# A change to a kernel

A Trainium2 kernel in Tile for eight cores. Each change is traced through the code before it is run; then its result is given, and at the end why.

## The inputs

From the reference program:

~~~python
kernel_name = 'mk_adaln_d2_jaxref_r4_e69bd3'
~~~

The reference program's inputs, by name, type and shape, before any split over the cores:

~~~text
L0_attn_x: bfloat16 [16, 512, 256]
L0_attn_q_proj_weight: bfloat16 [256, 256]
L0_attn_k_proj_weight: bfloat16 [256, 256]
L0_attn_v_proj_weight: bfloat16 [256, 256]
L0_attn_o_proj_weight: bfloat16 [256, 256]
L0_ffn_fc1_A: bfloat16 [64, 256, 64]
L0_ffn_fc1_B: bfloat16 [64, 64, 1024]
L0_ffn_fc2_A: bfloat16 [64, 1024, 64]
L0_ffn_fc2_B: bfloat16 [64, 64, 256]
L0_ffn_fc1_logits: bfloat16 [64]
L0_ffn_fc2_logits: bfloat16 [64]
L0_c: bfloat16 [16, 256]
L0_wmod: bfloat16 [256, 1536]
L1_attn_w_attn: bfloat16 [256, 768]
L1_attn_w_proj: bfloat16 [256, 256]
L1_ffn_W: bfloat16 [256, 256]
L1_ffn_b: bfloat16 [256]
L1_ffn_lora_down: bfloat16 [4, 100]
L1_ffn_lora_up: bfloat16 [50, 4]
L1_ffn_down_aux: bfloat16 [100, 256]
L1_ffn_up_aux: bfloat16 [256, 50]
L1_c: bfloat16 [16, 256]
L1_wmod: bfloat16 [256, 1536]
~~~

## The kernel

This version passes the check below.

~~~python
import concourse.bass as bass
import concourse.tile as tile
from concourse import mybir
from concourse.kernels.custom_comms.mesh import tile_mesh_allgather_device
ALL = ("core_a", "core_b", "hbm")
F32 = mybir.dt.float32
BF16 = mybir.dt.bfloat16
ACTF = mybir.ActivationFunctionType
ALU = mybir.AluOpType
GROUPS = [list(range(8))]
def input_shard_spec():
    return {
        "L0_attn_x": (ALL, None, None),
        "L0_c": (ALL, None),
        "L1_c": (ALL, None),
        "L0_ffn_fc1_B": (None, None, ALL),
        "L0_ffn_fc2_A": (None, ALL, None),
    }
def kernel(tc, ins, outs):
    nc = tc.nc
    out = outs[0]
    PE, ACT, DVE, POOL, SP = nc.tensor, nc.scalar, nc.vector, nc.gpsimd, nc.sync
    with (
        tc.sbuf_pool(name="w", bufs=1) as wp,
        tc.sbuf_pool(name="t", bufs=2) as tp,
        tc.psum_pool(name="ps", bufs=2) as psp,
    ):
        def pm(shape, dt=F32):
            return psp.tile(shape, dt, name="m", tag="m", bufs=2)
        def psl(shape, dt=F32):
            return psp.tile(shape, dt, name="s", tag="s", bufs=2)
        def po(shape, dt=F32):
            return psp.tile(shape, dt, name="o", tag="o", bufs=1)
        ACT.preload_act_table_set("natural_log_exp_and_others")
        ident = wp.tile([128, 128], BF16, name="ident")
        POOL.memset(ident[:], 0.0)
        POOL.affine_select(out=ident[:], in_=ident[:], compare_op=ALU.not_equal, fill=1.0, base=0,
                           pattern=[[-1, 128]], channel_multiplier=1)
        ones = wp.tile([128, 128], BF16, name="ones")
        POOL.memset(ones[:], 1.0)
        keep = wp.tile([128, 128], BF16, name="keep")
        POOL.memset(keep[:], 1.0)
        POOL.affine_select(out=keep[:], in_=keep[:], compare_op=ALU.is_ge, fill=0.0, base=0,
                           pattern=[[1, 128]], channel_multiplier=-1)
        pi = wp.tile([128, 1], mybir.dt.int32, name="pi")
        POOL.iota(pi[:], pattern=[[0, 1]], base=0, channel_multiplier=1)
        pb = wp.tile([128, 1], mybir.dt.int32, name="pb")
        DVE.tensor_scalar(pb[:], pi[:], 4, 1, ALU.arith_shift_right, ALU.bitwise_and)
        par = wp.tile([128, 2], F32, name="par")
        DVE.tensor_copy(par[:, 1:2], pb[:])
        DVE.tensor_scalar(par[:, 0:1], par[:, 1:2], -1.0, 1.0, ALU.mult, ALU.add)
        bd = wp.tile([128, 8, 17], BF16, name="bd")
        POOL.memset(bd[:], 1.0)
        POOL.affine_select(out=bd[:], in_=bd[:], compare_op=ALU.is_ge, fill=0.0, base=0,
                           pattern=[[-16, 8], [0, 17]], channel_multiplier=1)
        POOL.affine_select(out=bd[:], in_=bd[:], compare_op=ALU.is_ge, fill=0.0, base=15,
                           pattern=[[16, 8], [0, 17]], channel_multiplier=-1)
        epsb = wp.tile([128, 1], F32, name="epsb")
        POOL.memset(epsb[:], 1e-5)
        b78 = wp.tile([128, 1], F32, name="b78")
        POOL.memset(b78[:], 78.0)
        X = wp.tile([128, 8, 256], BF16, name="X")
        xin = ins["L0_attn_x"][:, :, :].rearrange("b (t p) d -> p (b t) d", p=128)
        SP.dma_start(out=X[:, 0:4, :], in_=xin[:, 0:4, :])
        c4 = wp.tile([4, 256], BF16, name="c4")
        ACT.dma_start(out=c4[0:2, :], in_=ins["L0_c"][:, :])
        ACT.dma_start(out=c4[2:4, :], in_=ins["L1_c"][:, :])
        wmod = []
        for l in range(2):
            w = wp.tile([128, 2, 1536], BF16, name=f"wmod{l}")
            wmod.append(w)
        ACT.dma_start(out=wmod[0][:], in_=ins["L0_wmod"][:, :].rearrange("(k p) n -> p k n", p=128))
        SP.dma_start(out=X[:, 4:8, :], in_=xin[:, 4:8, :])
        def loadw(key, parts, n, eng):
            t = wp.tile([128, parts, n], BF16, name=key)
            eng.dma_start(out=t[:], in_=ins[key][:, :].rearrange("(k p) n -> p k n", p=128))
            return t
        wq = loadw("L0_attn_q_proj_weight", 2, 256, SP)
        wk = loadw("L0_attn_k_proj_weight", 2, 256, SP)
        wv = loadw("L0_attn_v_proj_weight", 2, 256, SP)
        lg = []
        for i, key in enumerate(("L0_ffn_fc1_logits", "L0_ffn_fc2_logits")):
            col = wp.tile([64, 1], BF16, name=f"lgc{i}")
            row = wp.tile([64, 64], BF16, name=f"lgr{i}")
            with nc.allow_non_contiguous_dma(reason="64 logits"):
                ACT.dma_start(out=col[:], in_=ins[key][:].rearrange("(p o) -> p o", o=1))
            ACT.dma_start(out=row[:], in_=ins[key][:].rearrange("(o p) -> o p", o=1).to_broadcast([64, 64]))
            lg.append((col, row))
        A1 = wp.tile([128, 2, 64, 64], BF16, name="A1", tag="big0")
        B1 = wp.tile([128, 32, 128], BF16, name="B1")
        A2 = wp.tile([128, 64, 64], BF16, name="A2")
        B2 = wp.tile([128, 32, 256], BF16, name="B2", tag="big1")
        a1 = ins["L0_ffn_fc1_A"][:, :, :].rearrange("k (h p) r -> p h k r", p=128)
        for h in range(2):
            SP.dma_start(out=A1[:, h], in_=a1[:, h])
        SP.dma_start(out=B1[:], in_=ins["L0_ffn_fc1_B"][:, :, :].rearrange("(c e) r f -> (e r) c f", e=2))
        SP.dma_start(out=A2[:], in_=ins["L0_ffn_fc2_A"][:, :, :].rearrange("k f r -> f k r"))
        SP.dma_start(out=B2[:], in_=ins["L0_ffn_fc2_B"][:, :, :].rearrange("(c e) r d -> (e r) c d", e=2))
        wo = loadw("L0_attn_o_proj_weight", 2, 256, ACT)
        wattn = loadw("L1_attn_w_attn", 2, 768, ACT)
        ACT.dma_start(out=wmod[1][:], in_=ins["L1_wmod"][:, :].rearrange("(k p) n -> p k n", p=128))
        wproj = loadw("L1_attn_w_proj", 2, 256, ACT)
        wf = loadw("L1_ffn_W", 2, 256, ACT)
        upx = wp.tile([128, 2, 51], BF16, name="upx")
        ACT.dma_start(out=upx[:, :, 0:50], in_=ins["L1_ffn_up_aux"][:, :].rearrange("(k p) n -> p k n", p=128))
        with nc.allow_non_contiguous_dma(reason="bias column"):
            ACT.dma_start(out=upx[:, :, 50:51], in_=ins["L1_ffn_b"][:].rearrange("(k p o) -> p k o", p=128, o=1))
        lup = wp.tile([50, 4], BF16, name="lup")
        ACT.dma_start(out=lup[:], in_=ins["L1_ffn_lora_up"][:, :])
        ldn = wp.tile([4, 100], BF16, name="ldn")
        ACT.dma_start(out=ldn[:], in_=ins["L1_ffn_lora_down"][:, :])
        dax = wp.tile([100, 256], BF16, name="dax")
        ACT.dma_start(out=dax[:], in_=ins["L1_ffn_down_aux"][:, :])
        cf = wp.tile([4, 256], F32, name="cf")
        DVE.tensor_scalar(cf[:], c4[:], -1.0, 80.0, ALU.mult, ALU.min)
        ce = wp.tile([4, 256], F32, name="ce")
        ACT.activation(ce[:], cf[:], ACTF.Exp)
        DVE.tensor_scalar(ce[:], ce[:], 1.0, None, ALU.add)
        DVE.reciprocal(ce[:], ce[:])
        csf = wp.tile([4, 256], F32, name="csf")
        DVE.tensor_tensor(csf[:], c4[:], ce[:], ALU.mult)
        cs = wp.tile([4, 2, 256], BF16, name="cs")
        DVE.tensor_copy(cs[:, 0, :], csf[:])
        DVE.tensor_tensor(cs[:, 1, :], csf[:], cs[:, 0, :], ALU.subtract)
        csT = wp.tile([128, 2, 2, 4], BF16, name="csT")
        pt = pm([128, 2, 2, 4], BF16)
        for s in range(2):
            for k in range(2):
                PE.transpose(pt[:, s, k, :], cs[:, s, k * 128:(k + 1) * 128], ident[0:4, 0:4])
        DVE.tensor_copy(csT[:], pt[:])
        mods = []
        for l in range(2):
            ps = pm([128, 12, 2])
            for n in range(12):
                for k in range(2):
                    for s in range(2):
                        PE.matmul(ps[:, n, :], wmod[l][:, k, n * 128:(n + 1) * 128], csT[:, s, k, 2 * l:2 * l + 2],
                                  start=(k == 0 and s == 0), stop=(k == 1 and s == 1))
            md = wp.tile([128, 12, 2], F32, name=f"mods{l}")
            DVE.tensor_copy(md[:], ps[:])
            for i in (1, 4):
                DVE.tensor_scalar(md[:, 2 * i:2 * i + 2, :], md[:, 2 * i:2 * i + 2, :], 1.0, None, ALU.add)
            for i in (2, 5):
                g = md[:, 2 * i:2 * i + 2, :]
                sg = wp.tile([128, 2, 2], F32, name=f"sg{l}{i}")
                DVE.tensor_scalar(sg[:], g, 0.0, 2.0, ALU.is_ge, ALU.mult)
                DVE.scalar_tensor_tensor(g, g, -1.0, g, ALU.mult, ALU.max)
                DVE.tensor_scalar(g, g, 0.25, None, ALU.max)
                DVE.scalar_tensor_tensor(g, sg[:], -1.0, g, ALU.add, ALU.mult)
            mods.append(md)
        def gate_bc(l, i, b, dst):
            ps = pm([128, 256])
            gb_ = tp.tile([128, 2, 128], BF16, name="gbt", tag="gbt")
            for h in range(2):
                DVE.tensor_scalar(gb_[:, h], ones[:], mods[l][:, 2 * i + h, b:b + 1], None, ALU.mult)
                PE.matmul(ps[:, h * 128:(h + 1) * 128], gb_[:, h], ident[:], start=True, stop=True)
            DVE.tensor_copy(dst, ps[:])
        def transposed(src, name):
            ps = pm([128, 2, 256], BF16)
            for oh in range(2):
                for ih in range(2):
                    PE.transpose(ps[:, ih, oh * 128:(oh + 1) * 128], src[:, oh, ih * 128:(ih + 1) * 128], ident[:])
            d = wp.tile([128, 2, 256], BF16, name=name)
            ACT.copy(d[:], ps[:])
            return d
        wqT = transposed(wq, "wqT")
        wkT = transposed(wk, "wkT")
        wvT = transposed(wv, "wvT")
        def layernorm_T(l, which, b, name):
            st = tp.tile([128, 4, 6], F32, name="st", tag="st")
            mv = tp.tile([128, 4, 2], F32, name="mv", tag="mv")
            for t in range(4):
                DVE.bn_stats(st[:, t, :], X[:, 4 * b + t, :])
                DVE.bn_aggr(mv[:, t, :], st[:, t, :])
            rs = tp.tile([128, 4], F32, name="rs", tag="rs")
            ACT.activation(rs[:], mv[:, :, 1], ACTF.Ln, bias=epsb[:])
            ACT.activation(rs[:], rs[:], ACTF.Exp, scale=-0.5)
            xn = tp.tile([128, 4, 256], BF16, name="xn", tag="xn")
            ps = pm([128, 2, 512], BF16)
            for t in range(4):
                DVE.tensor_scalar(xn[:, t, :], X[:, 4 * b + t, :], mv[:, t, 0:1], rs[:, t:t + 1], ALU.subtract, ALU.mult)
                for h in range(2):
                    PE.transpose(ps[:, h, t * 128:(t + 1) * 128], xn[:, t, h * 128:(h + 1) * 128], ident[:])
            hT = tp.tile([128, 2, 512], BF16, name=name, tag=name)
            for h in range(2):
                DVE.tensor_scalar(hT[:, h, :], ps[:, h, :], mods[l][:, 2 * (3 * which + 1) + h, b:b + 1],
                                  mods[l][:, 2 * (3 * which) + h, b:b + 1], ALU.mult, ALU.add)
            return hT
        mine = wp.tile([128, 512], BF16, name="mine")
        every = wp.tile([128, 8, 512], BF16, name="every")
        def expert_weights(i):
            col, row = lg[i]
            cf_ = wp.tile([64, 1], F32, name=f"cf{i}")
            DVE.tensor_copy(cf_[:], col[:])
            gt = wp.tile([64, 64], F32, name=f"gt{i}")
            DVE.tensor_scalar(gt[:], row[:], cf_[:], None, ALU.is_gt)
            eq = wp.tile([64, 64], F32, name=f"eq{i}")
            DVE.tensor_scalar(eq[:], row[:], cf_[:], None, ALU.is_equal)
            POOL.affine_select(out=eq[:], in_=eq[:], compare_op=ALU.is_gt, fill=0.0, base=0,
                               pattern=[[-1, 64]], channel_multiplier=1)
            rank = wp.tile([64, 1], F32, name=f"rank{i}")
            DVE.tensor_tensor(gt[:], gt[:], eq[:], ALU.add)
            DVE.reduce_sum(rank[:], gt[:], axis=mybir.AxisListType.X)
            mx = wp.tile([64, 1], F32, name=f"mx{i}")
            DVE.reduce_max(mx[:], row[:], axis=mybir.AxisListType.X)
            DVE.tensor_scalar(mx[:], mx[:], -1.0, None, ALU.mult)
            e = wp.tile([64, 1], F32, name=f"e{i}")
            ACT.activation(e[:], cf_[:], ACTF.Exp, bias=mx[:])
            DVE.tensor_scalar(rank[:], rank[:], 32.0, None, ALU.is_lt)
            DVE.tensor_tensor(e[:], e[:], rank[:], ALU.mult)
            onesf = wp.tile([64, 128], F32, name=f"onesf{i}")
            POOL.memset(onesf[:], 1.0)
            diag = wp.tile([64, 64], F32, name=f"diag{i}")
            DVE.tensor_scalar(diag[:], onesf[:, 0:64], e[:], None, ALU.mult)
            POOL.affine_select(out=diag[:], in_=diag[:], compare_op=ALU.is_equal, fill=0.0, base=0,
                               pattern=[[-1, 64]], channel_multiplier=1)
            ps = pm([128, 65])
            PE.matmul(ps[:, 0:64], onesf[:], diag[:], start=True, stop=True)
            PE.matmul(ps[:, 64:65], onesf[:], e[:], start=True, stop=True)
            rz = wp.tile([128, 1], F32, name=f"rz{i}")
            DVE.reciprocal(rz[:], ps[:, 64:65])
            wbc = wp.tile([128, 32], F32, name=f"wbc{i}")
            pv = ps[:, 0:64].rearrange("p (c e) -> p e c", e=2)
            for ee in range(2):
                sl = slice(64 * ee, 64 * ee + 64)
                DVE.tensor_scalar(wbc[sl, :], pv[sl, ee, :], rz[sl, :], None, ALU.mult)
            return wbc
        def compose1():
            wbc = expert_weights(0)
            acc = [psl([128, 2, 512]), None]
            for h in range(2):
                pass
            for g in range(8):
                at = tp.tile([128, 4, 2, 128], BF16, name="at", tag="at")
                for h in range(2):
                    ps = pm([128, 4, 128], BF16)
                    for c in range(4):
                        k = 2 * (4 * g + c)
                        PE.transpose(ps[:, c, :], A1[:, h, k:k + 2, :].rearrange("p k r -> p (k r)"), ident[:])
                    DVE.tensor_tensor(at[:, :, h, :], ps[:],
                                      wbc[:, 4 * g:4 * g + 4].unsqueeze(2).to_broadcast([128, 4, 128]), ALU.mult)
                for c in range(4):
                    for h in range(2):
                        PE.matmul(acc[0][:, h, 0:128], at[:, c, h, :], B1[:, 4 * g + c, :],
                                  start=(g == 0 and c == 0), stop=(g == 7 and c == 3))
            for h in range(2):
                ACT.copy(mine[:, h * 128:(h + 1) * 128], acc[0][:, h, 0:128])
        def compose2():
            wbc = expert_weights(1)
            acc = psl([128, 2, 512])
            for g in range(8):
                at = tp.tile([128, 4, 128], BF16, name="at2", tag="at2")
                ps = pm([128, 4, 128], BF16)
                for c in range(4):
                    k = 2 * (4 * g + c)
                    PE.transpose(ps[:, c, :], A2[:, k:k + 2, :].rearrange("p k r -> p (k r)"), ident[:])
                DVE.tensor_tensor(at[:], ps[:],
                                  wbc[:, 4 * g:4 * g + 4].unsqueeze(2).to_broadcast([128, 4, 128]), ALU.mult)
                for c in range(4):
                    PE.matmul(acc[:, 0, 0:256], at[:, c, :], B2[:, 4 * g + c, :],
                              start=(g == 0 and c == 0), stop=(g == 7 and c == 3))
            ACT.copy(mine[:, 256:512], acc[:, 0, 0:256])
        Y = [None, None]
        def qkv0(b):
            hT = layernorm_T(0, 0, b, "hT")
            qT = wp.tile([128, 2, 512], BF16, name=f"qT{b}")
            kT = wp.tile([128, 2, 2, 512], BF16, name=f"kT{b}")
            va = wp.tile([128, 4, 16, 17], BF16, name=f"va{b}")
            kh = wp.tile([128, 2, 2, 128], BF16, name=f"kh{b}")
            qa = wp.tile([128, 2, 512], BF16, name=f"qa{b}")
            POOL.memset(va[:, :, :, 16:17], 1.0)
            for j in range(2):
                ps = pm([128, 512])
                for k in range(2):
                    PE.matmul(ps[:], wqT[:, k, j * 128:(j + 1) * 128], hT[:, k, :], start=(k == 0), stop=(k == 1))
                ACT.copy(qT[:, j, :], ps[:])
                DVE.tensor_scalar(qa[:, j, :].bitcast(mybir.dt.uint16), qT[:, j, :].bitcast(mybir.dt.uint16), 0x7FFF, None,
                                  ALU.bitwise_and)
                ps = pm([128, 512])
                for k in range(2):
                    PE.matmul(ps[:], wkT[:, k, j * 128:(j + 1) * 128], hT[:, k, :], start=(k == 0), stop=(k == 1))
                kf = tp.tile([128, 512], BF16, name="kf", tag="kf")
                rg = tp.tile([128, 4], F32, name="rg", tag="rg")
                DVE.tensor_scalar(kf[:], ps[:], 1.0, None, ALU.mult, ALU.max, accum_out=rg[:, 0:1])
                DVE.tensor_reduce(rg[:, 1:2], kf[:], axis=mybir.AxisListType.X, op=ALU.min)
                DVE.tensor_scalar(rg[:, 2:3], rg[:, 0:1], rg[:, 1:2], 0.5, ALU.add, ALU.mult)
                DVE.tensor_scalar(rg[:, 3:4], rg[:, 1:2], rg[:, 0:1], 0.5, ALU.subtract, ALU.mult)
                for e in range(2):
                    DVE.tensor_scalar(kT[:, e, j, :], kf[:], rg[:, 2:3], par[:, e:e + 1], ALU.subtract, ALU.mult)
                    DVE.tensor_scalar(kh[:, e, j, :], ones[:], rg[:, 3:4], par[:, e:e + 1], ALU.mult, ALU.mult)
            for t2 in range(2):
                ps = pm([128, 2, 256])
                for t in range(2):
                    for k in range(2):
                        PE.matmul(ps[:, t, :], hT[:, k, (2 * t2 + t) * 128:(2 * t2 + t + 1) * 128], wvT[:, k, :],
                                  start=(k == 0), stop=(k == 1))
                DVE.tensor_copy(va[:, 2 * t2:2 * t2 + 2, :, 0:16], ps[:].rearrange("p t (h c) -> p t h c", c=16))
            return qT, qa, kT, kh, va
        OFF = (0, 512, 896, 1152)
        def attn0(b, qT, qa, kT, kh, va):
            y = wp.tile([128, 4, 256], BF16, name=f"y{b}")
            for j in range(2):
                O = po([128, 2, 512])
                Ov = O[:, :, 0:272].rearrange("p a (t h c) -> p a t h c", t=2, h=8)
                for pr in range(4):
                    e, gp = pr // 2, pr % 2
                    P = tp.tile([128, 2, 1280], BF16, name="P", tag="P", bufs=2)
                    heads = [(2 * gp + i) for i in range(2)]
                    for kbs in ((0,), (1,), (2, 3)):
                        S = psl([128, 2, 512])
                        w = 0
                        for kb in kbs:
                            n = 512 - 128 * kb
                            for i, g in enumerate(heads):
                                r = slice(32 * g, 32 * g + 32)
                                PE.matmul(S[:, i, w:w + n], kT[r, e, j, kb * 128:(kb + 1) * 128],
                                          qT[r, j, kb * 128:512], start=True, stop=False)
                                PE.matmul(S[:, i, w:w + n], kh[r, e, j, :], qa[r, j, kb * 128:512],
                                          start=False, stop=True)
                            w += n
                        o = OFF[kbs[0]]
                        ACT.activation(P[:, :, o:o + w], S[:, :, 0:w], ACTF.Exp, scale=0.25, bias=b78[:])
                        for kb in kbs:
                            POOL.affine_select(out=P[:, :, OFF[kb]:OFF[kb] + 128], in_=P[:, :, OFF[kb]:OFF[kb] + 128],
                                               compare_op=ALU.is_ge, fill=0.0, base=0,
                                               pattern=[[0, 2], [1, 128]], channel_multiplier=-1)
                    for i, g in enumerate(heads):
                        h = 2 * g + e
                        for t in range(4):
                            for kb in range(t + 1):
                                PE.matmul(Ov[:, t // 2, t % 2, h, :],
                                          P[:, i, OFF[kb] + (t - kb) * 128:OFF[kb] + (t - kb + 1) * 128],
                                          va[:, kb, 8 * j + h, :], start=(kb == 0), stop=(kb == t))
                for a in range(2):
                    rd = tp.tile([128, 2, 8], F32, name="rd", tag="rd")
                    DVE.reciprocal(rd[:], Ov[:, a, :, :, 16])
                    for t in range(2):
                        DVE.tensor_tensor(y[:, 2 * a + t, 128 * j:128 * j + 128].rearrange("p (h c) -> p h c", c=16),
                                          Ov[:, a, t, :, 0:16], rd[:, t, :].unsqueeze(2).to_broadcast([128, 8, 16]), ALU.mult)
            return y
        def project_residual(b, y, wT):
            ps = pm([128, 2, 512], BF16)
            for t in range(4):
                for h in range(2):
                    PE.transpose(ps[:, h, t * 128:(t + 1) * 128], y[:, t, h * 128:(h + 1) * 128], ident[:])
            yT = tp.tile([128, 2, 512], BF16, name="yT", tag="yT")
            ACT.copy(yT[:], ps[:])
            for t2 in range(2):
                po_ = pm([128, 2, 256])
                for t in range(2):
                    for k in range(2):
                        PE.matmul(po_[:, t, :], yT[:, k, (2 * t2 + t) * 128:(2 * t2 + t + 1) * 128], wT[:, k, :],
                                  start=(k == 0), stop=(k == 1))
                xs = X[:, 4 * b + 2 * t2:4 * b + 2 * t2 + 2, :]
                DVE.tensor_tensor(xs, xs, po_[:], ALU.add)
        qkv = [qkv0(b) for b in range(2)]
        compose1()
        compose2()
        with tc.high_priority():
            tile_mesh_allgather_device(tc, every[:], mine[:], "R p f -> S p R f", replica_groups=GROUPS)
        woT = []
        for b in range(2):
            wg = wp.tile([128, 2, 256], BF16, name=f"wog{b}")
            for h in range(2):
                POOL.tensor_scalar(wg[:, h, :], wo[:, h, :], mods[0][:, 4 + h, b:b + 1], None, ALU.mult)
            woT.append(transposed(wg, f"woT{b}"))
        for b in range(2):
            y = attn0(b, *qkv[b])
            project_residual(b, y, woT[b])
        w2g = []
        for b in range(2):
            gbc = wp.tile([128, 256], BF16, name=f"gbc{b}")
            gate_bc(0, 5, b, gbc[:])
            w2 = wp.tile([128, 8, 256], BF16, name=f"w2g{b}", tag=("B1","A2")[b])
            DVE.tensor_tensor(w2[:], every[:, :, 256:512], gbc[:].unsqueeze(1).to_broadcast([128, 8, 256]), ALU.mult)
            w2g.append(w2)
        for b in range(2):
            hT = layernorm_T(0, 1, b, "hT")
            h1 = tp.tile([128, 8, 512], BF16, name="h1", tag="h1")
            for f2 in range(4):
                ps = psl([128, 2, 512])
                for f in range(2):
                    for k in range(2):
                        PE.matmul(ps[:, f, :], every[:, 2 * f2 + f, k * 128:(k + 1) * 128], hT[:, k, :],
                                  start=(k == 0), stop=(k == 1))
                ACT.activation(h1[:, 2 * f2:2 * f2 + 2, :], ps[:], ACTF.Gelu_apprx_tanh)
            for t2 in range(2):
                ps = pm([128, 2, 256])
                for t in range(2):
                    for f in range(8):
                        PE.matmul(ps[:, t, :], h1[:, f, (2 * t2 + t) * 128:(2 * t2 + t + 1) * 128], w2g[b][:, f, :],
                                  start=(f == 0), stop=(f == 7))
                xs = X[:, 4 * b + 2 * t2:4 * b + 2 * t2 + 2, :]
                DVE.tensor_tensor(xs, xs, ps[:], ALU.add)
        wpg, wfT, bias = [], [], []
        ps = pm([4, 50], BF16)
        PE.transpose(ps[:], lup[:], ident[0:50, 0:50])
        lupT = wp.tile([4, 50], BF16, name="lupT")
        DVE.tensor_copy(lupT[:], ps[:])
        ps = pm([50, 100])
        PE.matmul(ps[:], lupT[:], ldn[:], start=True, stop=True)
        G = wp.tile([50, 100], BF16, name="G")
        DVE.tensor_copy(G[:], ps[:])
        for b in range(2):
            gbc = wp.tile([128, 256], BF16, name=f"gbp{b}")
            gate_bc(1, 2, b, gbc[:])
            w = wp.tile([128, 2, 256], BF16, name=f"wpg{b}")
            POOL.tensor_tensor(w[:], wproj[:], gbc[:].unsqueeze(1).to_broadcast([128, 2, 256]), ALU.mult)
            wpg.append(w)
            wg = wp.tile([128, 2, 256], BF16, name=f"wfg{b}")
            ug = wp.tile([128, 2, 51], BF16, name=f"ug{b}")
            for h in range(2):
                POOL.tensor_scalar(wg[:, h, :], wf[:, h, :], mods[1][:, 10 + h, b:b + 1], None, ALU.mult)
                POOL.tensor_scalar(ug[:, h, :], upx[:, h, :], mods[1][:, 10 + h, b:b + 1], None, ALU.mult)
            ps = pm([50, 256], BF16)
            for h in range(2):
                PE.transpose(ps[:, h * 128:(h + 1) * 128], ug[:, h, 0:50], ident[:])
            ugT = wp.tile([50, 256], BF16, name=f"ugT{b}")
            DVE.tensor_copy(ugT[:], ps[:])
            ps = pm([1, 256], BF16)
            for h in range(2):
                PE.transpose(ps[:, h * 128:(h + 1) * 128], ug[:, h, 50:51], ident[:])
            br = wp.tile([1, 256], BF16, name=f"br{b}")
            DVE.tensor_copy(br[:], ps[:])
            bias.append(br)
            ps = pm([100, 256])
            PE.matmul(ps[:], G[:], ugT[:], start=True, stop=True)
            H = wp.tile([100, 256], BF16, name=f"H{b}")
            DVE.tensor_copy(H[:], ps[:])
            ps = pm([128, 2, 256])
            for ih in range(2):
                for oh in range(2):
                    PE.matmul(ps[:, ih, oh * 128:(oh + 1) * 128], wg[:, oh, ih * 128:(ih + 1) * 128], ident[:],
                              start=True, stop=False)
                    PE.matmul(ps[:, ih, oh * 128:(oh + 1) * 128], dax[:, ih * 128:(ih + 1) * 128],
                              H[:, oh * 128:(oh + 1) * 128], start=False, stop=True)
            w = wp.tile([128, 2, 256], BF16, name=f"wfT{b}")
            DVE.tensor_copy(w[:], ps[:])
            wfT.append(w)
        onerow = wp.tile([1, 512], BF16, name="onerow")
        POOL.memset(onerow[:], 1.0)
        negone = wp.tile([128, 1], F32, name="negone")
        POOL.memset(negone[:], -1.0)
        def phi(dst, ps):
            n = ps.shape[-1]
            e = tp.tile([128, n], F32, name="phie", tag="phie")
            ACT.activation(e[:], ps, ACTF.Exp, bias=negone[:])
            DVE.scalar_tensor_tensor(dst, e[:], 1.0, ps, ALU.min, ALU.max)
        def qkv1(b):
            hT = layernorm_T(1, 0, b, "hT")
            qT = wp.tile([128, 2, 512], BF16, name=f"qT{b}")
            kT = wp.tile([128, 2, 2, 512], BF16, name=f"kT{b}")
            kt = wp.tile([128, 4, 256], BF16, name=f"kt{b}")
            va = wp.tile([128, 4, 16, 17], BF16, name=f"va1{b}")
            POOL.memset(va[:, :, :, 16:17], 1.0)
            for j in range(2):
                ps = pm([128, 512])
                PE.matmul(ps[:], ones[0:1, :], onerow[:], start=True, stop=False)
                for k in range(2):
                    PE.matmul(ps[:], wattn[:, k, j * 128:(j + 1) * 128], hT[:, k, :], start=False, stop=(k == 1))
                phi(qT[:, j, :], ps[:])
                ps = pm([128, 512])
                PE.matmul(ps[:], ones[0:1, :], onerow[:], start=True, stop=False)
                for k in range(2):
                    PE.matmul(ps[:], wattn[:, k, 256 + j * 128:256 + (j + 1) * 128], hT[:, k, :], start=False, stop=(k == 1))
                kf = tp.tile([128, 512], BF16, name="kf", tag="kf")
                phi(kf[:], ps[:])
                for e in range(2):
                    DVE.tensor_scalar(kT[:, e, j, :], kf[:], par[:, e:e + 1], None, ALU.mult)
            for t in range(4):
                ps = pm([128, 512])
                PE.matmul(ps[:, 0:256], ones[0:1, :], onerow[:, 0:256], start=True, stop=False)
                for k in range(2):
                    PE.matmul(ps[:, 0:256], hT[:, k, t * 128:(t + 1) * 128], wattn[:, k, 256:512], start=False, stop=(k == 1))
                for k in range(2):
                    PE.matmul(ps[:, 256:512], hT[:, k, t * 128:(t + 1) * 128], wattn[:, k, 512:768],
                              start=(k == 0), stop=(k == 1))
                phi(kt[:, t, :], ps[:, 0:256])
                DVE.tensor_copy(va[:, t, :, 0:16], ps[:, 256:512].rearrange("p (h c) -> p h c", c=16))
            return qT, kT, kt, va
        def attn1(b, qT, kT, kt, va):
            y = wp.tile([128, 4, 256], BF16, name=f"y1{b}")
            for j in range(2):
                st = []
                kv = pm([128, 136])
                vj = [va[:, t, 8 * j:8 * j + 8, :].rearrange("p h c -> p (h c)") for t in range(4)]
                for t in range(3):
                    kv = pm([128, 136])
                    for s in range(t + 1):
                        PE.matmul(kv[:], kt[:, s, 128 * j:128 * j + 128], vj[s], start=(s == 0), stop=(s == t))
                    s_ = tp.tile([128, 136], BF16, name="kvs", tag="kvs", bufs=8)
                    DVE.tensor_tensor(s_[:], kv[:], bd[:].rearrange("p h c -> p (h c)"), ALU.mult)
                    st.append(s_)
                D = tp.tile([128, 8, 4, 128], BF16, name="D", tag="h1")
                for g in range(4):
                    r = slice(32 * g, 32 * g + 32)
                    S = psl([128, 2, 512])
                    for e in range(2):
                        for t in range(4):
                            PE.matmul(S[:, e, t * 128:(t + 1) * 128], kT[r, e, j, t * 128:(t + 1) * 128],
                                      qT[r, j, t * 128:(t + 1) * 128], start=True, stop=True)
                    DVE.tensor_tensor(D[:, 2 * g:2 * g + 2].rearrange("p e t q -> p (e t) q"),
                                      S[:].rearrange("p e (t q) -> p (e t) q", q=128),
                                      keep[:].unsqueeze(1).to_broadcast([128, 8, 128]), ALU.mult)
                O = po([128, 2, 512])
                Ov = O[:, :, 0:272].rearrange("p a (t h c) -> p a t h c", t=2, h=8)
                for t in range(4):
                    o = Ov[:, t // 2, t % 2]
                    if t:
                        PE.matmul(o.rearrange("p h c -> p (h c)"), qT[:, j, t * 128:(t + 1) * 128], st[t - 1][:],
                                  start=True, stop=True, skip_group_check=True)
                    for h in range(8):
                        PE.matmul(o[:, h, :], D[:, h, t, :], va[:, t, 8 * j + h, :], start=(t == 0), stop=True,
                                  skip_group_check=True)
                for a in range(2):
                    rd = tp.tile([128, 2, 8], F32, name="rd", tag="rd")
                    DVE.tensor_scalar(rd[:], Ov[:, a, :, :, 16], 1e-6, None, ALU.add)
                    DVE.reciprocal(rd[:], rd[:])
                    for t in range(2):
                        DVE.tensor_tensor(y[:, 2 * a + t, 128 * j:128 * j + 128].rearrange("p (h c) -> p h c", c=16),
                                          Ov[:, a, t, :, 0:16], rd[:, t, :].unsqueeze(2).to_broadcast([128, 8, 16]), ALU.mult)
            return y
        res = [tile_ for tile_ in (wp.tile([128, 8, 4, 256], BF16, name="res0", tag="big0"), wp.tile([128, 8, 4, 256], BF16, name="res1", tag="big1"))]
        ov = out[:, :, :].rearrange("(r b) (t p) d -> b p r t d", b=2, p=128)
        for b in range(2):
            q = qkv1(b)
            y = attn1(b, *q)
            project_residual(b, y, wpg[b])
            hT = layernorm_T(1, 1, b, "hT")
            for t2 in range(2):
                ps = pm([128, 2, 256])
                for t in range(2):
                    PE.matmul(ps[:, t, :], ones[0:1, :], bias[b][:], start=True, stop=False)
                    for k in range(2):
                        PE.matmul(ps[:, t, :], hT[:, k, (2 * t2 + t) * 128:(2 * t2 + t + 1) * 128], wfT[b][:, k, :],
                                  start=False, stop=(k == 1))
                xs = X[:, 4 * b + 2 * t2:4 * b + 2 * t2 + 2, :]
                DVE.tensor_tensor(xs, xs, ps[:], ALU.add)
            tile_mesh_allgather_device(tc, res[b][:].rearrange("p r t d -> p r (t d)"),
                                       X[:, 4 * b:4 * b + 4, :].rearrange("p t d -> p (t d)"),
                                       "R p f -> S p R f", replica_groups=GROUPS)
            for r in range(8):
                (SP if r % 2 else ACT).dma_start(out=ov[b][:, r], in_=res[b][:, r])
~~~

## The check

Each version is built for the chip and then run in the instruction-level simulator with its race detector on. The run must end, and the outputs must be finite and agree with the reference within bounds. A version can fail by a data race, a semaphore race, a deadlock, NaN or inf, wrong values, a read of memory that it has not written, or a refusal by the build. The simulator fills memory that was never written with NaN and refuses most reads of bytes that still belong to an earlier tile. Tile gives a tile its slot at its first write; tiles of one tag take their slots in the order in which the code first writes them, while other ready work may be reordered; a deadlock over slots is found when the kernel is built.

## Change 1, to the kernel above

~~~diff
--- before.py
+++ after.py
@@ -49,6 +49,14 @@
         par = wp.tile([128, 2], F32, name="par")
         DVE.tensor_copy(par[:, 1:2], pb[:])
         DVE.tensor_scalar(par[:, 0:1], par[:, 1:2], -1.0, 1.0, ALU.mult, ALU.add)
+        U16 = mybir.dt.uint16
+        sgn = wp.tile([128, 2], U16, name="sgn")
+        DVE.tensor_scalar(sgn[:], par[:], 32768.0, 32767.0, ALU.mult, ALU.add)
+        swp = wp.tile([128, 128], F32, name="swp", tag="swp")
+        iv = ident[:].rearrange("p (a x c) -> p a x c", x=2, c=16)
+        sv = swp[:].rearrange("p (a x c) -> p a x c", x=2, c=16)
+        for x_ in range(2):
+            DVE.tensor_copy(sv[:, :, x_, :], iv[:, :, 1 - x_, :])
         bd = wp.tile([128, 8, 17], BF16, name="bd")
         POOL.memset(bd[:], 1.0)
         POOL.affine_select(out=bd[:], in_=bd[:], compare_op=ALU.is_ge, fill=0.0, base=0,
@@ -86,6 +94,7 @@
                 ACT.dma_start(out=col[:], in_=ins[key][:].rearrange("(p o) -> p o", o=1))
             ACT.dma_start(out=row[:], in_=ins[key][:].rearrange("(o p) -> o p", o=1).to_broadcast([64, 64]))
             lg.append((col, row))
+        wo = loadw("L0_attn_o_proj_weight", 2, 256, ACT)
         A1 = wp.tile([128, 2, 64, 64], BF16, name="A1", tag="big0")
         B1 = wp.tile([128, 32, 128], BF16, name="B1")
         A2 = wp.tile([128, 64, 64], BF16, name="A2")
@@ -96,7 +105,6 @@
         SP.dma_start(out=B1[:], in_=ins["L0_ffn_fc1_B"][:, :, :].rearrange("(c e) r f -> (e r) c f", e=2))
         SP.dma_start(out=A2[:], in_=ins["L0_ffn_fc2_A"][:, :, :].rearrange("k f r -> f k r"))
         SP.dma_start(out=B2[:], in_=ins["L0_ffn_fc2_B"][:, :, :].rearrange("(c e) r d -> (e r) c d", e=2))
-        wo = loadw("L0_attn_o_proj_weight", 2, 256, ACT)
         wattn = loadw("L1_attn_w_attn", 2, 768, ACT)
         ACT.dma_start(out=wmod[1][:], in_=ins["L1_wmod"][:, :].rearrange("(k p) n -> p k n", p=128))
         wproj = loadw("L1_attn_w_proj", 2, 256, ACT)
@@ -155,15 +163,24 @@
                 DVE.tensor_scalar(gb_[:, h], ones[:], mods[l][:, 2 * i + h, b:b + 1], None, ALU.mult)
                 PE.matmul(ps[:, h * 128:(h + 1) * 128], gb_[:, h], ident[:], start=True, stop=True)
             DVE.tensor_copy(dst, ps[:])
-        def transposed(src, name):
+        def transposed(src, name, dup=False):
             ps = pm([128, 2, 256], BF16)
             for oh in range(2):
                 for ih in range(2):
                     PE.transpose(ps[:, ih, oh * 128:(oh + 1) * 128], src[:, oh, ih * 128:(ih + 1) * 128], ident[:])
+            if dup:
+                ds = []
+                pv = ps[:].rearrange("p i (a x c) -> p (i a) x c", x=2, c=16)
+                for e in range(2):
+                    d = wp.tile([128, 2, 256], BF16, name=f"{name}{e}")
+                    ACT.copy(d[:].rearrange("p i (a x c) -> p (i a) x c", x=2, c=16),
+                             pv[:, :, e, :].unsqueeze(2).to_broadcast([128, 16, 2, 16]))
+                    ds.append(d)
+                return ds
             d = wp.tile([128, 2, 256], BF16, name=name)
             ACT.copy(d[:], ps[:])
             return d
-        wqT = transposed(wq, "wqT")
+        wqD = transposed(wq, "wqD", dup=True)
         wkT = transposed(wk, "wkT")
         wvT = transposed(wv, "wvT")
         def layernorm_T(l, which, b, name):
@@ -260,34 +277,40 @@
                     PE.matmul(acc[:, 0, 0:256], at[:, c, :], B2[:, 4 * g + c, :],
                               start=(g == 0 and c == 0), stop=(g == 7 and c == 3))
             ACT.copy(mine[:, 256:512], acc[:, 0, 0:256])
-        Y = [None, None]
+        den = wp.tile([128, 2, 2, 4, 8], F32, name="den")
         def qkv0(b):
             hT = layernorm_T(0, 0, b, "hT")
-            qT = wp.tile([128, 2, 512], BF16, name=f"qT{b}")
-            kT = wp.tile([128, 2, 2, 512], BF16, name=f"kT{b}")
+            qx = wp.tile([128, 2, 2, 512], BF16, name=f"qx{b}")
+            kx = wp.tile([128, 2, 2, 512], BF16, name=f"kx{b}")
             va = wp.tile([128, 4, 16, 17], BF16, name=f"va{b}")
-            kh = wp.tile([128, 2, 2, 128], BF16, name=f"kh{b}")
-            qa = wp.tile([128, 2, 512], BF16, name=f"qa{b}")
             POOL.memset(va[:, :, :, 16:17], 1.0)
+            kf = tp.tile([128, 2, 512], BF16, name="kf", tag="kf")
+            rg = tp.tile([128, 4, 2], F32, name="rg", tag="rg")
             for j in range(2):
                 ps = pm([128, 512])
                 for k in range(2):
-                    PE.matmul(ps[:], wqT[:, k, j * 128:(j + 1) * 128], hT[:, k, :], start=(k == 0), stop=(k == 1))
-                ACT.copy(qT[:, j, :], ps[:])
-                DVE.tensor_scalar(qa[:, j, :].bitcast(mybir.dt.uint16), qT[:, j, :].bitcast(mybir.dt.uint16), 0x7FFF, None,
-                                  ALU.bitwise_and)
-                ps = pm([128, 512])
-                for k in range(2):
                     PE.matmul(ps[:], wkT[:, k, j * 128:(j + 1) * 128], hT[:, k, :], start=(k == 0), stop=(k == 1))
-                kf = tp.tile([128, 512], BF16, name="kf", tag="kf")
-                rg = tp.tile([128, 4], F32, name="rg", tag="rg")
-                DVE.tensor_scalar(kf[:], ps[:], 1.0, None, ALU.mult, ALU.max, accum_out=rg[:, 0:1])
-                DVE.tensor_reduce(rg[:, 1:2], kf[:], axis=mybir.AxisListType.X, op=ALU.min)
-                DVE.tensor_scalar(rg[:, 2:3], rg[:, 0:1], rg[:, 1:2], 0.5, ALU.add, ALU.mult)
-                DVE.tensor_scalar(rg[:, 3:4], rg[:, 1:2], rg[:, 0:1], 0.5, ALU.subtract, ALU.mult)
+                DVE.tensor_scalar(kf[:, j, :], ps[:], 1.0, None, ALU.mult, ALU.max, accum_out=rg[:, 0, j:j + 1])
+                DVE.tensor_reduce(rg[:, 1, j:j + 1], kf[:, j, :], axis=mybir.AxisListType.X, op=ALU.min)
                 for e in range(2):
-                    DVE.tensor_scalar(kT[:, e, j, :], kf[:], rg[:, 2:3], par[:, e:e + 1], ALU.subtract, ALU.mult)
-                    DVE.tensor_scalar(kh[:, e, j, :], ones[:], rg[:, 3:4], par[:, e:e + 1], ALU.mult, ALU.mult)
+                    ps = pm([128, 512])
+                    for k in range(2):
+                        PE.matmul(ps[:], wqD[e][:, k, j * 128:(j + 1) * 128], hT[:, k, :], start=(k == 0), stop=(k == 1))
+                    ACT.copy(qx[:, e, j, :], ps[:])
+            for e in range(2):
+                DVE.tensor_scalar(qx[:, e].bitcast(U16), qx[:, e].bitcast(U16), sgn[:, e:e + 1], None, ALU.bitwise_and)
+            DVE.tensor_tensor(rg[:, 2, :], rg[:, 0, :], rg[:, 1, :], ALU.add)
+            DVE.tensor_tensor(rg[:, 3, :], rg[:, 1, :], rg[:, 0, :], ALU.subtract)
+            pr_ = pm([128, 2])
+            PE.matmul(pr_[:], swp[:], rg[:, 3, :], start=True, stop=True)
+            be = tp.tile([128, 2, 2], F32, name="be", tag="be")
+            t1 = tp.tile([128, 2], F32, name="t1", tag="t1")
+            for e in range(2):
+                DVE.tensor_scalar(be[:, e, :], pr_[:], par[:, 1 - e:2 - e], 0.5, ALU.mult, ALU.mult)
+                DVE.tensor_scalar(t1[:], rg[:, 2, :], par[:, e:e + 1], 0.5, ALU.mult, ALU.mult)
+                DVE.tensor_tensor(be[:, e, :], be[:, e, :], t1[:], ALU.subtract)
+                for j in range(2):
+                    DVE.tensor_scalar(kx[:, e, j, :], kf[:, j, :], par[:, e:e + 1], be[:, e, j:j + 1], ALU.mult, ALU.add)
             for t2 in range(2):
                 ps = pm([128, 2, 256])
                 for t in range(2):
@@ -295,9 +318,9 @@
                         PE.matmul(ps[:, t, :], hT[:, k, (2 * t2 + t) * 128:(2 * t2 + t + 1) * 128], wvT[:, k, :],
                                   start=(k == 0), stop=(k == 1))
                 DVE.tensor_copy(va[:, 2 * t2:2 * t2 + 2, :, 0:16], ps[:].rearrange("p t (h c) -> p t h c", c=16))
-            return qT, qa, kT, kh, va
+            return qx, kx, va
         OFF = (0, 512, 896, 1152)
-        def attn0(b, qT, qa, kT, kh, va):
+        def attn0(b, qx, kx, va):
             y = wp.tile([128, 4, 256], BF16, name=f"y{b}")
             for j in range(2):
                 O = po([128, 2, 512])
@@ -313,10 +336,8 @@
                             n = 512 - 128 * kb
                             for i, g in enumerate(heads):
                                 r = slice(32 * g, 32 * g + 32)
-                                PE.matmul(S[:, i, w:w + n], kT[r, e, j, kb * 128:(kb + 1) * 128],
-                                          qT[r, j, kb * 128:512], start=True, stop=False)
-                                PE.matmul(S[:, i, w:w + n], kh[r, e, j, :], qa[r, j, kb * 128:512],
-                                          start=False, stop=True)
+                                PE.matmul(S[:, i, w:w + n], kx[r, e, j, kb * 128:(kb + 1) * 128],
+                                          qx[r, e, j, kb * 128:512], start=True, stop=True)
                             w += n
                         o = OFF[kbs[0]]
                         ACT.activation(P[:, :, o:o + w], S[:, :, 0:w], ACTF.Exp, scale=0.25, bias=b78[:])
@@ -332,8 +353,10 @@
                                           P[:, i, OFF[kb] + (t - kb) * 128:OFF[kb] + (t - kb + 1) * 128],
                                           va[:, kb, 8 * j + h, :], start=(kb == 0), stop=(kb == t))
                 for a in range(2):
+                    dn = den[:, b, j, 2 * a:2 * a + 2, :]
+                    DVE.tensor_scalar(dn, Ov[:, a, :, :, 16], 1e-37, None, ALU.max)
                     rd = tp.tile([128, 2, 8], F32, name="rd", tag="rd")
-                    DVE.reciprocal(rd[:], Ov[:, a, :, :, 16])
+                    DVE.reciprocal(rd[:], dn)
                     for t in range(2):
                         DVE.tensor_tensor(y[:, 2 * a + t, 128 * j:128 * j + 128].rearrange("p (h c) -> p h c", c=16),
                                           Ov[:, a, t, :, 0:16], rd[:, t, :].unsqueeze(2).to_broadcast([128, 8, 16]), ALU.mult)
@@ -353,20 +376,21 @@
                                   start=(k == 0), stop=(k == 1))
                 xs = X[:, 4 * b + 2 * t2:4 * b + 2 * t2 + 2, :]
                 DVE.tensor_tensor(xs, xs, po_[:], ALU.add)
-        qkv = [qkv0(b) for b in range(2)]
+        y0 = [None, None]
+        qk = qkv0(0)
+        y0[0] = attn0(0, *qk)
+        qk = qkv0(1)
+        y0[1] = attn0(1, *qk)
         compose1()
         compose2()
-        with tc.high_priority():
-            tile_mesh_allgather_device(tc, every[:], mine[:], "R p f -> S p R f", replica_groups=GROUPS)
+        tile_mesh_allgather_device(tc, every[:], mine[:], "R p f -> S p R f", replica_groups=GROUPS)
         woT = []
         for b in range(2):
             wg = wp.tile([128, 2, 256], BF16, name=f"wog{b}")
             for h in range(2):
                 POOL.tensor_scalar(wg[:, h, :], wo[:, h, :], mods[0][:, 4 + h, b:b + 1], None, ALU.mult)
             woT.append(transposed(wg, f"woT{b}"))
-        for b in range(2):
-            y = attn0(b, *qkv[b])
-            project_residual(b, y, woT[b])
+            project_residual(b, y0[b], woT[b])
         w2g = []
         for b in range(2):
             gbc = wp.tile([128, 256], BF16, name=f"gbc{b}")
@@ -377,6 +401,8 @@
         for b in range(2):
             hT = layernorm_T(0, 1, b, "hT")
             h1 = tp.tile([128, 8, 512], BF16, name="h1", tag="h1")
+            if b == 1:
+                pass
             for f2 in range(4):
                 ps = psl([128, 2, 512])
                 for f in range(2):
@@ -448,10 +474,10 @@
             DVE.scalar_tensor_tensor(dst, e[:], 1.0, ps, ALU.min, ALU.max)
         def qkv1(b):
             hT = layernorm_T(1, 0, b, "hT")
-            qT = wp.tile([128, 2, 512], BF16, name=f"qT{b}")
-            kT = wp.tile([128, 2, 2, 512], BF16, name=f"kT{b}")
+            qT = wp.tile([128, 2, 512], BF16, name=f"qT{b}", tag=f"qx{b}")
+            kT = wp.tile([128, 2, 2, 512], BF16, name=f"kT{b}", tag=f"kx{b}")
             kt = wp.tile([128, 4, 256], BF16, name=f"kt{b}")
-            va = wp.tile([128, 4, 16, 17], BF16, name=f"va1{b}")
+            va = wp.tile([128, 4, 16, 17], BF16, name=f"va1{b}", tag=f"va{b}")
             POOL.memset(va[:, :, :, 16:17], 1.0)
             for j in range(2):
                 ps = pm([128, 512])
@@ -479,7 +505,7 @@
                 DVE.tensor_copy(va[:, t, :, 0:16], ps[:, 256:512].rearrange("p (h c) -> p h c", c=16))
             return qT, kT, kt, va
         def attn1(b, qT, kT, kt, va):
-            y = wp.tile([128, 4, 256], BF16, name=f"y1{b}")
+            y = wp.tile([128, 4, 256], BF16, name=f"y1{b}", tag=f"y{b}")
             for j in range(2):
                 st = []
                 kv = pm([128, 136])
~~~

### Trace

**1. The diff, hunk by hunk.**
- Constants: new `sgn` [128,2] uint16 and `swp` [128,128] F32, built from `par` and `ident`.
- `wo` load: moved earlier in the code, still issued by ACT between the logits and `wattn`.
- `transposed(..., dup)`: `wqD` is two [128,2,256] tiles replacing `wqT`.
- `qkv0`: `qx`, `kx` [128,2,2,512] replace `qT`, `qa`, `kT`, `kh`; `kf` and `rg` hold both j; new PSUM `pr_` (tag m), new `be`, `t1`.
- `attn0`: one score matmul instead of an accumulating pair; new `den` with a floor of 1e-37.
- Order: qkv0(0), attn0(0), qkv0(1), attn0(1), both composes, gather without high priority, then projections.
- An `if b == 1: pass`, and tags `qx{b}`, `kx{b}`, `va{b}`, `y{b}` reused by layer 1.

**2. `sgn`.** `pb` is (p >> 4) & 1, `par[:, 1]` equals it, and `par[:, 0]` is its complement. `par*32768+32767` gives 65535 or 32767, both exact in fp32 and within uint16. So `sgn[:, e]` is 0xFFFF on partitions of parity e and 0x7FFF on the rest.

**3. `swp`.** The views have a=4, x=2, c=16, so 128 columns. For x_=0 columns 0..15 receive ident columns 16..31; for x_=1 columns 16..31 receive 0..15. The last group a=3 is covered by the same slice, so all 128 columns are written. The matrix swaps p with p±16 and is symmetric, so it needs no transposing as `lhsT`.

**4. `transposed` with dup.** `ps` is [128,2,256] BF16. In `"p i (a x c) -> p (i a) x c"`, a has 8 values of stride 32 and i has stride 256 = 8·32, so (i a) merges to 16. `pv[:, :, e, :]` is [128,16,16], broadcast to [128,16,2,16], matching the destination. ScalarE reads BF16 from PSUM, which is legal, with three free dims. For e=0, columns 0..15 and 16..31 both hold head 0; for e=1 both hold head 1. All 256 columns per i are written.

**5. `qx`.** For j=0, e=0 the matmul uses `wqD[0][:, k, 0:128]`, giving each 32-row group two copies of its even head. The last trip, j=1, e=1, fills `qx[:, 1, 1, :]`. All four quarters exist before `qx[:, e].bitcast(U16)` is rewritten in place; the tile dependency orders DVE after ACT. Is a uint16 [P,1] pointer legal under `bitwise_and`? The Trainium skill's page on DVE scalar operands says pointer scalars may be read at their own dtype, uint16 among those probed, and that raw-bit mode leaves scalars unconverted. It spells out the raw case for a 4-byte pointer and zero extension for a uint16 stream, so a 2-byte raw pointer is the less documented case. Data, output and scalar are all uint16, and a zero-extended mask gives the AND intended. Nothing printed refuses it.

Result: parity-e rows keep q, the other rows hold |q| of the same head.

**6. `rg`, `pr_`, `be`.** `rg[:, 0, j]` is max and `rg[:, 1, j]` is min, written for j=0 and 1 before rows 2 and 3 are formed. Row 2 is max+min, row 3 is min−max. `PE.matmul(pr_[:], swp[:], rg[:, 3, :])` has K=128, M=128, N=2 with both operands F32, as `onesf` with `diag` has; it lands in one bank. Each VectorE reader of `pr_` takes only one PSUM tensor.

For e=0 on a parity-0 row: `par[:, 1:2]` is 0, so the first term is 0 and `t1` = mid; `be` = −mid. On a parity-1 row: the first term is 0.5·(min−max) of partner p−16 and `t1` is 0; `be` is minus the partner's half range. For e=1, `par[:, 0:1]` gives the mirror image. Both `be[:, e, :]` slices are written before use.

**7. `kx` against the old algebra.** `kf*par+be` gives k−mid on own rows and −half on the others. Summed over 32 rows with `qx`, that is Σq(k−mid) − Σ|q|·half. The old pair was `(kf-mid)*par_e` with q plus `rg3*par_e` with |q|: the same sum, with the same BF16 rounding of both parts. Both `kx` scalars are F32, as one shared scalar dtype requires.

**8. Score matmuls.** For kbs=(0,) w=512, for (1,) 384, for (2,3) 256 then 128 at offset 256. Could the second `start=True` in one bank lose the first result? It clears bits over the bank but not data, and each region now has a single matmul, so nothing accumulates. Operands share `r`, so row groups agree. Heads i=0 and 1 use different row groups and different banks, since `S[:, i]` is 2 KiB.

**9. `den`.** `den[:, b, j, 2a:2a+2, :]` is [128,2,8], matching `Ov[:, a, :, :, 16]`. The read comes after all heads' matmuls through tile dependencies. The floor makes the reciprocal at most 1e37 and leaves ordinary sums alone.

**10. Slots.** `qx0` is last read in attn0(0), long before qkv1(0) first writes `qT0` under its tag; `kx` and `va` likewise. Is the ones column of `va1` lost? Its memset is repeated in `qkv1`. `y0[0]` lives until `project_residual(0, ...)`, and `y1` is written after it. `swp`, `den` and `sgn` are never displaced. `kf` of both sizes shares a tag sized to the larger.

PSUM stays m 2 banks, s 4, o 2: eight. In code order tag s goes through all attn0 tiles, then `acc` of each compose, then the FFN, then the `S` tiles of attn1; no early tile needs a later one. `pr_` depends only on earlier m tiles whose readers finish.

**11. Space.** Per partition, additions are about 1024 (`wqD`), 512 (`swp`), 512 (`den`) and 2048 (`kf`), plus small tiles. Removals are 2048 across the q/k tiles, and 4352 for `va1` and 4096 for `y1` now shared. The total falls.

**12. Moves.** `wo` is loaded once, before use; its old line is gone. The gather reads `mine` after all three ACT copies; priority changes no dependency. The gather's inner lines are not printed. `project_residual` updates X after both layer norms read it. The `pass` does nothing.

**13. Weighing.** No fault was found. The riskiest new access is the uint16 pointer mask; `sgn = wp.tile([128, 2], U16, ...)` with both streams bitcast to U16 closes it as far as printed. The outputs are expected to agree with the reference; a builder refusal of that scalar is the main residual risk.

Verdict before the run: it passes the check (chance of passing: 77 in 100).

### Result

The version passed the check.

## Why change 1 passed

A near version was refused by the build:

~~~text
ValueError: Not enough space for pool "t" with 55.875 kb per partition, max_allocated=0 in MemoryType.SB. There was 53.125 kb per partition left
Pool allocated at kernel.py:31
~~~

From that version to this one:

~~~diff
--- before.py
+++ after.py
@@ -50,7 +50,8 @@
         DVE.tensor_copy(par[:, 1:2], pb[:])
         DVE.tensor_scalar(par[:, 0:1], par[:, 1:2], -1.0, 1.0, ALU.mult, ALU.add)
-        alph = wp.tile([128, 2], F32, name="alph")
-        DVE.tensor_scalar(alph[:], par[:], 2.0, -1.0, ALU.mult, ALU.add)
-        swp = wp.tile([128, 128], F32, name="swp")
+        U16 = mybir.dt.uint16
+        sgn = wp.tile([128, 2], U16, name="sgn")
+        DVE.tensor_scalar(sgn[:], par[:], 32768.0, 32767.0, ALU.mult, ALU.add)
+        swp = wp.tile([128, 128], F32, name="swp", tag="swp")
         iv = ident[:].rearrange("p (a x c) -> p a x c", x=2, c=16)
         sv = swp[:].rearrange("p (a x c) -> p a x c", x=2, c=16)
@@ -296,5 +297,7 @@
                     for k in range(2):
                         PE.matmul(ps[:], wqD[e][:, k, j * 128:(j + 1) * 128], hT[:, k, :], start=(k == 0), stop=(k == 1))
-                    ACT.activation(qx[:, e, j, :], ps[:], ACTF.Prelu, alpha=alph[:, e:e + 1])
+                    ACT.copy(qx[:, e, j, :], ps[:])
+            for e in range(2):
+                DVE.tensor_scalar(qx[:, e].bitcast(U16), qx[:, e].bitcast(U16), sgn[:, e:e + 1], None, ALU.bitwise_and)
             DVE.tensor_tensor(rg[:, 2, :], rg[:, 0, :], rg[:, 1, :], ALU.add)
             DVE.tensor_tensor(rg[:, 3, :], rg[:, 1, :], rg[:, 0, :], ALU.subtract)
@@ -472,8 +475,8 @@
         def qkv1(b):
             hT = layernorm_T(1, 0, b, "hT")
-            qT = wp.tile([128, 2, 512], BF16, name=f"qT{b}", tag=f"va{b}x")
+            qT = wp.tile([128, 2, 512], BF16, name=f"qT{b}", tag=f"qx{b}")
             kT = wp.tile([128, 2, 2, 512], BF16, name=f"kT{b}", tag=f"kx{b}")
             kt = wp.tile([128, 4, 256], BF16, name=f"kt{b}")
-            va = wp.tile([128, 4, 16, 17], BF16, name=f"va1{b}")
+            va = wp.tile([128, 4, 16, 17], BF16, name=f"va1{b}", tag=f"va{b}")
             POOL.memset(va[:, :, :, 16:17], 1.0)
             for j in range(2):
@@ -503,5 +506,5 @@
             return qT, kT, kt, va
         def attn1(b, qT, kT, kt, va):
-            y = wp.tile([128, 4, 256], BF16, name=f"y1{b}")
+            y = wp.tile([128, 4, 256], BF16, name=f"y1{b}", tag=f"y{b}")
             for j in range(2):
                 st = []
~~~

SBUF space was the place most likely to break. The near version's message says pool "t" needed 55.875 kb while 53.125 kb remained, which is 2.75 kb short. Every tile whose allocation differs comes from `wp`, whose size sets what "t" finds left; the change from `ACTF.Prelu` to a copy and a mask allocates nothing beyond `sgn` in place of `alph`.

There `qT` sat under `tag=f"va{b}x"`, a tag that no other printed tile uses, while `va1{b}` and `y1{b}` had no shared tag. Per partition these are 2048, 2176 and 2048 bytes, so two batches take 4096 + 4352 + 4096 = 12544 bytes, or 12.25 KiB.

In the passing version `tag=f"qx{b}"`, `tag=f"va{b}"` and `tag=f"y{b}"` place them in layer 0's slots. That should leave about 65.375 kb for "t", 9.5 kb more than it needs; this sum was not run separately. Tiles of one tag share slots sized to the largest, and the 4096-byte `qx` slot holds the 2048-byte `qT`.

The reuse is sound because `attn0` and `project_residual` have read the layer-0 tiles earlier in code order than `qkv1` and `attn1` write the layer-1 ones. The deciding rule comes from the message: both pools must fit one partition.

The trace in hindsight. The forecast was right. Steps 10 and 11 decided it: slot reuse in code order, and a total that falls. Recounted, additions are 1024 + 512 + 512 + 2048 = 4096 bytes and removals 2048 + 4352 + 4096 = 10496, so the net fall is 6400 bytes before small tiles. 

Step 5 left open whether the uint16 pointer scalar under `bitwise_and` is accepted. The pass settles that for the build and the simulator, not for the chip. Step 12 rested on the gather's inner lines, which are not printed.

To carry over. When a change adds persistent tiles in one phase of a kernel, add up which later-phase tiles share their tags and which get slots of their own, and check that the earlier tile's last read comes before the later tile's first write.
